# A change to a kernel

A Trainium2 kernel in raw Bass. Each change is traced through the code before it is run; then its result is given, and at the end why.

## The inputs

From the reference program:

~~~python
kernel_name = 'mk_conv_attn_hybrid_d2_conv_nchw256_r4_ddac19'
~~~

The reference program's inputs, by name, type and shape:

~~~text
x: float32 [4, 64, 56, 56]
L0_conv_w1c: float32 [32, 64]
L0_conv_b1c: float32 [32]
L0_conv_w2c: float32 [32, 64]
L0_conv_b2c: float32 [32]
L0_conv_w3c: float32 [64, 64]
L0_conv_b3c: float32 [64]
L0_conv_bn1_g: float32 [32]
L0_conv_bn1_b: float32 [32]
L0_conv_bn1_m: float32 [32]
L0_conv_bn1_v: float32 [32]
L0_conv_cw1: float32 [32, 32]
L0_conv_bn2_g: float32 [32]
L0_conv_bn2_b: float32 [32]
L0_conv_bn2_m: float32 [32]
L0_conv_bn2_v: float32 [32]
L0_conv_cw2: float32 [8, 32]
L0_conv_cw2_b: float32 [8]
L1_attn_att_w: float32 [192]
L1_attn_z_w: float32 [64, 128]
L1_attn_z_b: float32 [64]
L1_attn_r_w: float32 [64, 128]
L1_attn_r_b: float32 [64]
L1_attn_f_w: float32 [64, 128]
L1_attn_f_b: float32 [64]
L1_ffn_Wg: float32 [64, 8]
L1_ffn_bg: float32 [8]
L1_ffn_W1: float32 [8, 64, 256]
L1_ffn_b1: float32 [8, 256]
L1_ffn_W2: float32 [8, 256, 64]
L1_ffn_b2: float32 [8, 64]
~~~

## The kernel

This version passes the check below. Parts that the changes do not touch are left out, as marked.

~~~python
from contextlib import ExitStack
import numpy as np
import concourse.bass as bass
from concourse import mybir
F32 = mybir.dt.float32
F16 = mybir.dt.float16
ALU = mybir.AluOpType
ACT = mybir.ActivationFunctionType
AX = mybir.AxisListType
B, C, H, W = 4, 64, 56, 56
PIX = H * W
PAIRS = B // 2
# ... lines 13 to 18 left out
CH = ROWS * W
NCH = H // ROWS
# ... lines 21 to 25 left out
BANK = 512
# ... lines 27 to 41 left out
def conv_prepare(nc, x, consts, tok_c, cst, tok, x1, x2p, x3st, x3_dram, x3_sent):
    with ExitStack() as ctx:
        def sb(name, shape, dt=F32):
            return ctx.enter_context(nc.sbuf_tensor(name, shape, dt))
        def sem(name):
            return ctx.enter_context(nc.semaphore(name))
# ... lines 48 to 59 left out
        psx = ctx.enter_context(nc.psum_tensor("cp_psx", [128, 2, 4, BANK], F32))
# ... lines 61 to 80 left out
        def mat(name, i=0, n=128):
            a = CONV_COLS[name][0] + i * n
            return cst[:, a:a + n]
        with nc.Block() as block:
            @block.sync
            def _(sp):
# ... lines 87 to 90 left out
                sp.dma_start(tok[:, :], tok_c).then_inc(tok_in, 16)
# ... lines 92 to 104 left out
            def _(v):
# ... lines 106 to 124 left out
                v.tensor_scalar(cwt[:, :], mat("cw1"), tmp[:, 1:2], None, ALU.mult).then_inc(bn_ready, 1)
                v.wait_ge(cw_turned, 1)
                v.tensor_copy(mat("cw1"), psx[:, 1, 0, 0:128]).then_inc(cw_copied, 1)
# ... lines 128 to 143 left out
                for t in range(PAIRS):
                    v.tensor_scalar(xn[:, t, :], xin[:, t, :], gm[:, t, 0:1], rstd[:, t:t + 1],
                                    ALU.subtract, ALU.mult).then_inc(xn_ready, 1)
# ... lines 147 to 161 left out
            def _(act):
# ... lines 163 to 165 left out
                for k in range(NCH):
                    act.wait_ge(conv_done, k + 1)
                    ps = psx[:, k % 2, :, 0:CH]
# ... lines 169 to 179 left out
            def _(pe):
                pe.wait_ge(c_in, 16)
                pe.wait_ge(bn_ready, 1)
                pe.transpose(psx[:, 1, 0, 0:128], cwt[:, :], mat("ident")).then_inc(cw_turned, 1)
# ... lines 184 to 200 left out
def conv_main(nc, x, cst, front, win, x3_dram, x3_sent, conv_out, tres_in, last_in):
    with ExitStack() as ctx:
        def sb(name, shape, dt=F32):
            return ctx.enter_context(nc.sbuf_tensor(name, shape, dt))
        def psum(name, shape):
            return ctx.enter_context(nc.psum_tensor(name, shape, F32))
        def sem(name):
            return ctx.enter_context(nc.semaphore(name))
# ... lines 209 to 216 left out
        rden = sb("cm_rden", [128, CH])
# ... lines 218 to 236 left out
        den_done = sem("cm_den_done")
        den_out = sem("cm_den_out")
        rden_done = sem("cm_rden_done")
# ... lines 240 to 244 left out
        SHIFT_D, EXP_D, SUM_D = 2, 3, 4
        HALVES = 2 * STEPS
        def mat(name, n=128):
            a = CONV_COLS[name][0]
            return cst[:, a:a + n]
# ... lines 250 to 261 left out
        tres, xa = tokens_of_front(front), second_window(win)
# ... lines 263 to 267 left out
        with nc.Block() as block:
            @block.sync
            def _(sp):
                sp.sem_inc(out_free, 1)
                sp.wait_ge(x3_sent, 64)
                def body(i, par, known):
# ... lines 274 to 289 left out
                    if known == NCH:
                        sp.wait_ge(sub_done, NCH * STEPS)
                        sp.wait_ge(prod_done, (NCH - 1) * HALVES)
                        for t in range(PAIRS):
                            fetch(t, slice(0, PIX - CH), tres_in[t])
                            sp.dma_start(xa[:, t, :], x[2 * t:2 * t + 2].rearrange("b c h w -> (b c) (h w)")) \
                                .then_inc(tres_in[t], 16)
# ... lines 297 to 307 left out
            def _(v):
# ... lines 309 to 346 left out
                def product(c, par, k, known_c):
# ... lines 348 to 353 left out
                    for hs in range(2):
# ... lines 355 to 359 left out
                        v.tensor_tensor(prod[:, hs, :, :].rearrange("p s (r c) -> p s r c", c=W), wv,
                                        ev.rearrange("p s (r c) -> p s r c", c=W), ALU.mult).then_inc(prod_done, 1)
                def window_count(c, par, known_c):
                    return 64 * (c // 2 + 1) if known_c is not None else (c - par) * 32 + 64
                def output(c):
                    v.wait_ge(den_out, c + 1)
                    v.reciprocal(rden[:, :], rden[:, :]).then_inc(rden_done, 1)
                    v.wait_ge(rden_done, c + 1)
                    v.tensor_tensor(cout[:, :, :], cout[:, :, :], rden[:, :].unsqueeze(1).broadcast_to([128, 2, CH]),
                                    ALU.mult).then_inc(out_done, 1)
# ... lines 370 to 390 left out
            def _(act):
# ... lines 392 to 415 left out
                def body(i, par, known):
                    for j in range(STEPS):
# ... lines 418 to 423 left out
                        if j == SUM_D + 1 and (known is None or known >= 2):
                            act.wait_ge(den_done, i - 1)
                            act.copy(rden[:, :], ps_lg[:, 0:CH]).then_inc(den_out, 1)
# ... lines 427 to 440 left out
            def _(pe):
# ... lines 442 to 452 left out
                def logits(c, par, k, known_c, den_chunk):
                    if not (known_c == 0 and k == 0):
                        pe.wait_ge(logit_out, c * STEPS + k)
                    if den_chunk is not None:
                        pe.wait_ge(acc_out, den_chunk + 1)
                        pe.matmul(ps_lg[:, 0:CH], mat("tap_sum_all"), dsum[:, :], start=True,
                                  stop=True).then_inc(den_done, 1)
# ... lines 460 to 483 left out
                def body(i, par, known):
                    for j in range(STEPS):
# ... lines 486 to 488 left out
                        den = i - 2 if j == SUM_D + 1 and (known is None or known >= 2) else None
# ... lines 490 to 492 left out
                        elif den is not None:
                            pe.wait_ge(acc_out, den + 1)
                            pe.matmul(ps_lg[:, 0:CH], mat("tap_sum_all"), dsum[:, :], start=True,
                                      stop=True).then_inc(den_done, 1)
# ... lines 497 to 501 left out
NT = -(-PIX // TT)
# ... lines 503 to 507 left out
EP = E // 2
BACK = 13
# ... lines 510 to 516 stand in the diff
TVEC = {n: i for i, n in enumerate(["keep", "one", "wa", "wb", "wc", "bz", "br", "bf"])}
def tokens_of_front(front):
    return front[:, 0:PAIRS * PIX].rearrange("p (t n) -> p t n", t=PAIRS)
def second_window(win):
    return win[:, 1, :, :].rearrange("p s n -> p (s n)")[:, 0:PAIRS * PIX].rearrange("p (t n) -> p t n", t=PAIRS)
def columns_of(k):
    return slice(k * CH, (k + 1) * CH) if isinstance(k, int) else bass.ds(k * CH, CH)
def column_of(k):
    return slice(k, k + 1) if isinstance(k, int) else bass.ds(k, 1)
def tile_tokens(n):
# ... lines 527 to 533 stand in the diff
        def psum(name, shape):
            return ctx.enter_context(nc.psum_tensor(name, shape, F32))
        def sem(name):
            return ctx.enter_context(nc.semaphore(name))
# ... lines 538 to 544 stand in the diff
        mpart = sb("at_mpart", [NORM, QT, NCH])
        mtop = sb("at_mtop", [NORM, QT])
# ... lines 547 to 552 stand in the diff
        mhalf = sb("at_mhalf", [128, 2 * NT])
        flat = attn[:, :, :].rearrange("p b n -> p (b n)")
        sq = [flat[:, t * NT * 128:(t + 1) * NT * 128].rearrange("p (n c) -> p n c", c=128) for t in range(PAIRS)]
        hi = [attn[:, B - PAIRS + t, :].bitcast(F16)[:, 0:PIX] for t in range(PAIRS)]
        lo = [attn[:, B - PAIRS + t, :].bitcast(F16)[:, PIX:2 * PIX] for t in range(PAIRS)]
        ps_s = psum("at_ps_s", [128, 2, 2, BANK])
        ps_m = psum("at_ps_m", [128, 2, BANK])
        ps_a = psum("at_ps_a", [128, 2, BANK])
        SL = (NT + 1) // 2
# ... lines 562 to 576 left out
        ready = sem("at_ready")
        chain = sem("at_chain")
        split = sem("at_split")
        spread = [sem(f"at_spread{t}") for t in range(PAIRS)]
# ... lines 581 to 584 left out
        rough_max = sem("at_rough_max")
        top_done = sem("at_top_done")
# ... lines 587 to 595 stand in the diff
            return tok[:, a:a + n]
        def vec(name):
            a = TOK_COLS["tvec"][0] + TVEC[name]
            return tok[:, a:a + 1]
        def tiles(s):
            return range(2 * s, min(NT, 2 * s + 2))
        def prob_of(s):
            return prob_last[:, :].unsqueeze(1) if s == SL - 1 else prob[:, s % NP, :, :]
        def steps(eng, body):
            assert NCH % 2 == 1
            for b in range(B):
                body(b, 0, b * NCH, b % 2)
                body(b, 1, b * NCH + 1, (b + 1) % 2)
                with eng.Fori(0, (NCH - 3) // 2) as pair:
# ... lines 610 to 613 left out
        def before(b, q, n):
            return (b - 1, NCH + q - n) if isinstance(q, int) and q < n else (b, q - n)
        def first_bank(k):
            return ps_s[:, k % 4 // 2, k % 2, 0:CH]
        with nc.Block() as block:
            @block.sync
            def _(sp):
# ... lines 621 to 638 stand in the diff
                pool.memset(mhalf[:, :], -0.5).then_inc(mhalf_set, 1)
                pool.wait_ge(mhalf_set, 1)
# ... lines 641 to 644 left out
            def _(pe):
                def turn(t, g):
                    if t * NG + g >= 2:
                        pe.wait_ge(turned_out, t * NG + g - 1)
                    for n in group_tiles(g):
                        w = tile_tokens(n)
                        ins = pe.transpose(ps_m[0:w, (t * NG + g) % 2, (n % GROUP) * 128:(n % GROUP) * 128 + 128],
                                           tres[:, t, n * TT:n * TT + w], mat("ident"))
# ... lines 653 to 664 left out
                def rough_scores(b, q, i, par, e):
                    a, kb = divmod(e, NCH)
                    if e >= 2:
                        pe.wait_ge(rough_max, i * RO + e - 1)
                    elif e == 0 and not (b == 0 and isinstance(q, int) and q == 0):
                        pe.wait_ge(top_half, i)
# ... lines 671 to 676 left out
                def scores(m, k, n, par, s, a):
                    if a == 0 and s < SL - 1 and not (isinstance(n, int) and n == 0 and s < 2):
                        pe.wait_ge(exp_done, n * SL + s - 1)
# ... lines 680 to 684 left out
                    if a == len(tiles(s)) - 1:
                        ins.then_inc(score_done, 1)
                def sums(m, n, par, s, a):
                    if a == 0:
                        if s == 0 and not (isinstance(n, int) and n == 0):
                            pe.wait_ge(attn_out, n)
                        pe.wait_ge(exp_done, n * SL + s + 1)
# ... lines 692 to 698 left out
                pe.matmul(ps_s[:, 0, 1, 0:1], mat("drop"), vec("wb"), start=True, stop=True).then_inc(folded, 1)
# ... lines 700 to 703 left out
                pe.wait_ge(ready, 1)
                for t in range(PAIRS):
# ... lines 706 to 708 left out
                    if t == 0:
                        pe.wait_ge(back_out, NG)
                        for k in range(NCH):
                            if k >= 4:
                                pe.wait_ge(vl_done, k - 3)
# ... lines 714 to 719 stand in the diff
                    late = before(b, q, 2)[0]
                    attend = step != (0, 0)
                    if step == (0, 1):
                        pe.wait_ge(vl_done, NCH)
                        pe.wait_ge(back_out, PAIRS * NG)
                    if step == (PAIRS, 0):
                        pe.wait_ge(spread[1], 64)
                    for s in range(SL):
                        rough = [e for e in range(PER_SLOT * s, PER_SLOT * (s + 1)) if e < RO and b < B]
                        for a in range(2):
                            if attend and s >= LAG and a < len(tiles(s - LAG)):
                                sums(m, i - 1, 1 - par, s - LAG, a)
                            elif attend and s < LAG and step != (0, 1) and a < len(tiles(SL - LAG + s)):
                                sums(late, i - 2, par, SL - LAG + s, a)
                            if a == 0 and rough:
                                rough_scores(b, q, i, par, rough[0])
                        for a in range(2):
                            if attend and a < len(tiles(s)):
                                if s == 0 and a == 0:
                                    pe.wait_ge(top_in, i * 16)
# ... lines 740 to 745 stand in the diff
                                         mat("ident")[0:NORM, 0:NORM]).then_inc(top_turned, 1)
                        if s == PROJECT_AT and b < B - 1:
                            pe.wait_ge(rough_max, i * RO + RO - 1)
                            project(b + 1, q, ps_m[:, par, 0:CH])
                steps(pe, body)
# ... lines 751 to 756 stand in the diff
                    act.wait_ge(v_done, u + 1)
                    act.activation(vh[:, b, columns_of(k)], bank, ACT.Identity,
                                   bias=vbias[:, :]).then_inc(vh_done, 1)
                def body(b, q, i, par):
                    step = (b, q) if isinstance(q, int) else None
                    if step == (0, 0):
                        first_half(1)
                    if step == (0, 1):
                        act.wait_ge(ready, 2)
                    for s in range(SL):
                        if step != (0, 0):
                            n = i - 1
                            act.wait_ge(score_done, n * SL + s + 1)
                            if s == SL - 1 and step != (0, 1):
                                act.wait_ge(sum_done, n * SL)
                            elif NP <= s < SL - 1:
                                act.wait_ge(sum_done, n * SL + s - NP + 1)
                            elif s < NP and step != (0, 1):
                                act.wait_ge(sum_done, n * SL + s - NP)
# ... lines 776 to 787 left out
                def square(t):
                    act.wait_ge(centred, t + 1)
                    act.activation(sq[t], xT[:, t, :, :], ACT.Square).then_inc(squared, 1)
                def turn_back_out(t, g):
# ... lines 792 to 794 left out
                    act.copy(xhat[:, t, tiles[0] * TT:tiles[0] * TT + n],
                             ps_a[:, (t * NG + g) % 2, 0:n]).then_inc(back_out, 1)
# ... lines 797 to 809 left out
                act.wait_ge(ready, 1)
# ... lines 811 to 816 left out
            def _(v):
# ... lines 818 to 829 left out
                def add(t):
                    v.wait_ge(tres_in[t], 32)
                    early, late = slice(0, PIX - CH), slice(PIX - CH, PIX)
                    v.tensor_tensor(tres[:, t, early], tres[:, t, early], xa[:, t, early], ALU.add)
                    v.wait_ge(last_in[t], 16)
                    v.tensor_tensor(tres[:, t, late], tres[:, t, late], xa[:, t, late], ALU.add).then_inc(added, 1)
# ... lines 836 to 842 left out
                def variance(t):
                    v.wait_ge(squared, t + 1)
                    link(v.tensor_reduce(var[:, t, :], sq[t].rearrange("p n (i c) -> p (n i) c", i=2), AX.X, ALU.add))
                    v.tensor_scalar(var[:, t, :], var[:, t, :], 1.0 / C, EPS, ALU.mult, ALU.add).then_inc(var_done, 1)
                def normalize(t):
                    v.wait_ge(rstd_done, t + 1)
                    v.tensor_tensor(rows(t), rows(t), rstd[:, t, :].unsqueeze(2).broadcast_to([128, 2 * NT, C]),
                                    ALU.mult).then_inc(normed, 1)
                def second_half(t):
                    v.wait_ge(hi_done, t + 1)
                    v.scalar_tensor_tensor(out=lo[t], in0=xhat[:, t, :], scalar=vec("keep"), in1=hi[t],
                                           op0=ALU.mult, op1=ALU.subtract).then_inc(split, 1)
                def ones(t):
                    v.wait_ge(back, (t + 1) * NG)
                    for c in (C - 1, 2 * C - 1):
                        v.memset(xT[:, t, 0:NT - 1, c], 1.0)
                        ins = v.memset(xT[0:LAST, t, NT - 1:NT, c], 1.0)
                    return ins
                for t in range(PAIRS):
                    link(v.memset(xT[LAST:128, t, NT - 1, :], 0.0))
                v.memset(prob_last[:, :], 0.0).then_inc(attn_out, 1)
# ... lines 864 to 867 left out
                        ins = v.tensor_scalar(proj[part, i, 64 * d:64 * d + 64], mat("drop")[part, 0:64],
                                              vec("wc")[part], None, ALU.mult)
                link(ins)
                for i in range(2):
                    part = slice(64 * i, 64 * i + 64)
                    v.tensor_copy(proj[part, i, 63:64], vec("wa")[part])
                v.wait_ge(folded, 1)
                v.tensor_copy(wa[:, :], ps_s[:, 0, 0, 0:3 * C])
                v.tensor_copy(vbias[:, :], ps_s[:, 0, 1, 0:1]).then_inc(ready, 1)
# ... lines 877 to 885 left out
                normalize(1)
                second_half(0)
# ... lines 888 to 896 stand in the diff
                        if b < B:
                            v.wait_ge(rough_done, i * RO + e + 1)
                            v.tensor_reduce(mpart[:, e // NCH, e % NCH:e % NCH + 1], ps_m[0:NORM, (e + par) % 2, 0:CH],
# ... lines 900 to 908 stand in the diff
                        v.wait_ge(top_turned, i + 1)
# ... lines 910 to 920 stand in the diff
        def sem(name):
            return ctx.enter_context(nc.semaphore(name))
# ... lines 923 to 926 left out
        HP2 = HT // EP
        ffn = sb("ffn", [128, FFN_N])
# ... lines 929 to 935 stand in the diff
        rstd = sb("ge_rstd", [128, R])
        mhalf = sb("ge_mhalf", [128, R])
# ... lines 938 to 946 left out
        ps = ctx.enter_context(nc.psum_tensor("ge_ps", [128, 8, BANK], F32))
        g3 = hid[:, 0:6, :].rearrange("p (g j) n -> p g j n", j=3)
        own = [attn[:, 2 * t:2 * t + 2, :].rearrange("p b n -> p (b n)") for t in range(PAIRS)]
# ... lines 950 to 953 left out
        ps_o, ps_w, ps_t, ps_n = ps[:, 2:4], ps[:, 4], ps[:, 5], ps[:, 6:8]
        def hidden_banks(b):
            return (0, 1) if b == 0 else (0, 1, 6, 7)
# ... lines 957 to 967 stand in the diff
        dve = sem("ge_dve")
        wt_zero = sem("ge_wt_zero")
# ... lines 970 to 999 left out
        def mat(name, i=0, n=128):
            cols, tile = (FFN_COLS, ffn) if name in FFN_COLS else (TOK_COLS, tok)
            a = cols[name][0] + i * n
            return tile[:, a:a + n]
        def vec(name):
            a = TOK_COLS["tvec"][0] + TVEC[name]
            return tok[:, a:a + 1]
        def rows(t):
            return xT[:, t, :, :].rearrange("p n (i c) -> p (n i) c", i=2)
# ... lines 1009 to 1016 stand in the diff
            for k in range(NCH):
                body(0, k, k, (0, k - 1) if k else None)
            for b in range(1, B):
                body(b, 0, b * NCH, (b - 1, NCH - 1))
                with eng.Fori(0, NCH // 2) as pair:
                    for i in (1, 2):
                        k = pair * 2 + i
                        body(b, k, b * NCH + k, (b, pair * 2 + i - 1))
        with nc.Block() as block:
# ... lines 1026 to 1033 stand in the diff
                        part_i = slice(64 * i, 64 * i + 64)
                        sp.dma_start(own16[t][0:64, i, :], hi[t][part_i, :]).then_inc(stacked[t], 16)
                        sp.dma_start(own16[t][64:128, i, :], lo[t][part_i, :]).then_inc(stacked[t], 16)
                def body(b, k, u, before):
                    sp.wait_ge(res_done, u + 1)
                    i = b % 2
                    sp.dma_start(bass.AP(tensor=out.tensor, offset=b * C * PIX + k * CH, ap=[[PIX, C], [1, CH]]),
                                 tres[64 * i:64 * i + 64, b // 2, columns_of(k)]).then_inc(sent, 16)
                units(sp, body)
# ... lines 1043 to 1064 stand in the diff
                        pe.matmul(ps[64 * i:64 * i + 64, n % 4, 0:CH], mat("wx", 2 * j + i, C), xhat[:, t, at],
                                  start=True, stop=False, tile_position=(0, 64 * i))
                    for i in range(2):
                        ins = pe.matmul(ps[64 * i:64 * i + 64, n % 4, 0:CH], wa[:, j * C:(j + 1) * C],
                                        attn[:, 2 * t + i, at], start=False, stop=True, tile_position=(0, 64 * i))
# ... lines 1070 to 1091 left out
                def logits(t):
                    pe.wait_ge(back_out, (t + 1) * NG)
                    for n in range(NT):
                        w = tile_tokens(n)
                        ins = pe.matmul(ps_n[0:w, 1, 16 * n:16 * n + 16], xhat[:, t, n * TT:n * TT + w],
                                        mat("wg", 0, 2 * E), start=True, stop=True)
                    ins.then_inc(logits_done, 1)
                def turn_weights(t, g):
# ... lines 1100 to 1102 left out
                    for n in group_tiles(g):
                        w = tile_tokens(n)
                        ins = pe.transpose(ps_n[0:16, g % 2, n % GROUP * TT:n % GROUP * TT + w],
# ... lines 1106 to 1126 stand in the diff
                    gate(1, i // 3, i % 3)
                    if i < 2:
# ... lines 1129 to 1134 stand in the diff
                def aside(k, j):
                    if k == 0 and j % 2 == 0 and j // 2 < NG:
# ... lines 1137 to 1145 left out
                def outer(j, u, before):
# ... lines 1147 to 1189 left out
                def fold(b, u):
# ... lines 1191 to 1202 left out
            def _(act):
# ... lines 1204 to 1211 left out
                def turn_out(t, g):
# ... lines 1213 to 1215 left out
                    act.copy(xT[0:w, t, tiles[0]:tiles[-1] + 1, :].rearrange("p n c -> p (n c)"),
                             ps_n[0:w, g % 2, 0:128 * len(tiles)]).then_inc(turned_out, 1)
                def square(t):
                    act.wait_ge(centred, t + 1)
                    act.activation(sq[t], xT[:, t, :, :], ACT.Square).then_inc(squared, 1)
                def turn_back_out(t, g):
                    at, n = tokens_of(g)
                    act.wait_ge(back, t * NG + g + 1)
                    act.copy(xhat[:, t, at:at + n], ps_n[:, g % 2, 0:n]).then_inc(back_out, 1)
                def first_half(t):
                    act.wait_ge(back_out, (t + 1) * NG)
                    act.copy(hi[t], xhat[:, t, :]).then_inc(hi_done, 1)
# ... lines 1228 to 1230 left out
                act.wait_ge(ffn_in, 16)
                act.copy(w1h[:, :], mat("w1", 0, E * HID)).then_inc(cast, 1)
                act.copy(spread16[:, :], mat("spread", 0, 2 * EP * 128)).then_inc(cast, 1)
# ... lines 1234 to 1260 left out
                def body(b, k, u, before):
                    for j in range(HT):
                        n = order(j // HP2)[j % HP2][0]
                        act.wait_ge(h_done, u * HT + j + 1)
                        if before or j >= NHB:
                            act.wait_ge(o_done, u * EP + j // HP2 - 1)
                        act.activation(hid[:, j % NHB, :], ps[:, hidden_bank(b, j), 0:CH], ACT.Gelu,
                                       bias=mat("b1", n, 1)).then_inc(gelu_done, 1)
# ... lines 1269 to 1273 left out
            def _(v):
                n_dve = [0]
                def link(ins):
# ... lines 1277 to 1287 stand in the diff
                    z, r, f = (g3[:, g % 2, j, :] for j in range(3))
                    v.wait_ge(in_t[t], 16)
                    v.wait_ge(tanh_done, 3 * (g + 1))
                    v.scalar_tensor_tensor(out=r, in0=r, scalar=1.0, in1=xhat[:, t, at], op0=ALU.add, op1=ALU.mult)
                    link(v.scalar_tensor_tensor(out=f, in0=f, scalar=1.0, in1=z, op0=ALU.add, op1=ALU.mult))
                    link(v.tensor_tensor(r, r, f, ALU.add))
                    v.scalar_tensor_tensor(out=tres[:, t, at], in0=r, scalar=0.5, in1=tres[:, t, at],
                                           op0=ALU.mult, op1=ALU.add).then_inc(used, 1)
                def means(t):
                    v.wait_ge(turned_out, NG * (t + 1))
                    link(v.tensor_reduce(mean[:, :], rows(t), AX.X, ALU.add))
                    link(v.tensor_scalar(mean[:, :], mean[:, :], 1.0 / C, None, ALU.mult))
                def centre(t):
                    v.tensor_tensor(rows(t), rows(t), mean[:, :].unsqueeze(2).broadcast_to([128, R, C]),
                                    ALU.subtract).then_inc(centred, 1)
                def variance(t):
                    v.wait_ge(squared, t + 1)
                    link(v.tensor_reduce(var[:, :], sq[t].rearrange("p n (i c) -> p (n i) c", i=2), AX.X, ALU.add))
                    v.tensor_scalar(var[:, :], var[:, :], 1.0 / C, EPS, ALU.mult, ALU.add).then_inc(var_done, 1)
                def normalize(t):
                    v.wait_ge(rstd_done, t + 1)
                    v.tensor_tensor(rows(t), rows(t), rstd[:, :].unsqueeze(2).broadcast_to([128, R, C]),
                                    ALU.mult).then_inc(normed, 1)
                def second_half(t):
                    v.wait_ge(hi_done, t + 1)
                    v.tensor_tensor(lo[t], xhat[:, t, :], hi[t], ALU.subtract).then_inc(split, 1)
# ... lines 1314 to 1338 left out
                def weights(t):
                    v.wait_ge(exp_done, t + 1)
                    link(v.tensor_scalar(best[:, 3, :], best[:, 2, :], 1.0, None, ALU.add))
                    link(v.reciprocal(best[:, 0, :], best[:, 3, :]))
                    link(v.tensor_tensor(best[:, 1, :], best[:, 2, :], best[:, 0, :], ALU.mult))
                    v.tensor_tensor(one1[:, :, :], one1[:, :, :], wide_best(0), ALU.mult)
                    link(v.tensor_tensor(eq[:, :, :], eq[:, :, :], wide_best(1), ALU.mult))
                    v.tensor_tensor(lg[:, :, :], one1[:, :, :], eq[:, :, :], ALU.add).then_inc(w_done, 1)
                def weights_out(t, g):
                    at, n = tokens_of(g)
                    v.wait_ge(w_turned, t * NG + g + 1)
                    src = ps_n[0:16, g % 2, 0:n]
                    link(v.tensor_copy(wt[0:16, t, at:at + n], src))
                    v.tensor_tensor(wt[32:48, t, at:at + n], src, wt[0:16, t, at:at + n],
# ... lines 1353 to 1370 stand in the diff
                        v.tensor_tensor(w1l[:, :], mat("w1", 0, E * HID), w1h[:, :], ALU.subtract).then_inc(w1l_done, 1)
                residual_of_gates(1, 0)
# ... lines 1373 to 1411 left out
                def body(b, k, u, before):
                    for ep in range(EP):
# ... lines 1414 to 1423 left out
                        v.scalar_tensor_tensor(out=part[:, ep, :], in0=ps_o[:, ep % 2, 0:CH], scalar=mat("b2", ep, 1),
                                               in1=wide[:, :], op0=ALU.add,
                                               op1=ALU.mult).then_inc(part_done, 1)
# ... lines 1427 to 1458 left out
def token_constants(w):
    f = np.float32
    tok = np.zeros((128, TOK_N), f)
    ffn = np.zeros((128, FFN_N), f)
    def put(name, a, i=0):
        cols, out = (FFN_COLS, ffn) if name in FFN_COLS else (TOK_COLS, tok)
        at = cols[name][0] + i * a.shape[1]
        out[:a.shape[0], at:at + a.shape[1]] = a
    put("ident", np.eye(128, dtype=f))
    drop = np.eye(C, dtype=f)
    drop[C - 1, :] = -1.0
    drop[C - 1, C - 1] = 0.0
    put("drop", np.tile(drop, (2, 2)))
    for j, n in enumerate(("z", "r", "f")):
        g = w[f"L1_attn_{n}_w"]
        m = np.zeros((2, C, 2, C), f)
        for i in range(2):
# ... lines 1476 to 1482 stand in the diff
    put("w1", np.tile(w["L1_ffn_W1"].transpose(1, 0, 2).reshape(C, E * HID), (2, 1)))
    put("w2", w["L1_ffn_W2"].reshape(HT, 128, C).transpose(1, 0, 2).reshape(128, HT * C))
    put("b1", w["L1_ffn_b1"].reshape(HT, 128).T)
    put("b2", w["L1_ffn_b2"].reshape(EP, 2 * C).T)
    m = np.zeros((2, C, 2, E), f)
# ... lines 1488 to 1490 left out
    put("bg", np.tile(w["L1_ffn_bg"], (128, 2)))
    put("rank", np.tile(np.arange(E, 0, -1, dtype=f), (128, 2)))
    m = np.zeros((128, 2, EP, 2, C), f)
# ... lines 1494 to 1502 left out
    v[:, TVEC["wa"]] = np.tile(a[:C], 2)
# ... lines 1504 to 1507 left out
    put("tvec", v)
    return tok, ffn
def build(nc, x, conv_c, tok_c, ffn_c, out):
    x3_dram = nc.dram_tensor("x3_dram", (B * NH, SP, STAGE), F32).ap()
    conv_out = nc.dram_tensor("conv_out", (B, C, PIX), F32).ap()
    t1_dram = nc.dram_tensor("t1_dram", (PAIRS, 128, PIX), F32).ap()
    with ExitStack() as whole:
        def sb(name, shape):
            return whole.enter_context(nc.sbuf_tensor(name, shape, F32))
        def sems(name, n):
            return [whole.enter_context(nc.semaphore(f"{name}{i}")) for i in range(n)]
        front = sb("front", [128, PIX + PADDED])
        win = sb("win", [128, 2, SP, WIN])
        tok = sb("tok", [128, TOK_N])
# ... lines 1522 to 1527 stand in the diff
            x3st = win_flat[:, 0:2 * STAGE].rearrange("p (s n) -> p s n", s=2)
            conv_prepare(nc, x, conv_c, tok_c, cst, tok, front[:, 0:PIX], front[:, PIX:PIX + PADDED], x3st, x3_dram,
                         x3_sent)
            conv_main(nc, x, cst, front, win, x3_dram, x3_sent, conv_out, tres_in, last_in)
        tres = tokens_of_front(front)
        xT = win_flat[:, 0:PAIRS * NT * 128].rearrange("p (t n c) -> p t n c", t=PAIRS, c=128)
        xhat = second_window(win)
# ... lines 1535 to 1542 stand in the diff
    def put(name, a, i=0):
        at = CONV_COLS[name][0] + i * a.shape[1]
        out[:, at:at + a.shape[1]] = a
    for name, src in (("w1", w["L0_conv_w1c"]), ("w2", w["L0_conv_w2c"])):
        for t in range(PAIRS):
            m = np.zeros((2, C, B, CR), f)
# ... lines 1549 to 1552 left out
    for s in range(2):
        for t in range(PAIRS):
            m = np.zeros((2, C, B, 4, NH), f)
# ... lines 1556 to 1584 left out
def kernel(**inputs):
# ... lines 1586 to 1588 left out
    tok_c, ffn_c = token_constants(w)
# ... lines 1590 to 1596 left out
~~~

## The check

Each version is built for the chip and then run in the instruction-level simulator with its race detector on. The run must end, and the outputs must be finite and agree with the reference within bounds. A version can fail by a data race, a semaphore race, a deadlock, NaN or inf, wrong values, a read of memory that it has not written, or a refusal by the build. The simulator fills memory that was never written with NaN and refuses most reads of bytes that still belong to an earlier tile. The race detector takes semaphore waits and drains, with what follows from them, as order. Queue order serves between TensorE's matmuls and transposes, except in the row-tile case below; on another engine it does not order a compute instruction's write after an earlier compute instruction's read, whatever the distance. It also counts as data races, when nothing orders them, two engines on one PSUM bank and 32-partition quadrant, reads included; two matmuls from different row tiles of one tiling mode into one bank and quadrant; and two Pool instructions in which different Q7 cores both read or both write the same 16 partitions, the cores being counted from each operand's start partition. A wait on an engine's compute instruction covers its earlier compute instructions. Most reads of SBUF or PSUM bytes last written under another tensor's name are refused, padding included.

## Change 1, to the kernel above

~~~diff
--- before.py
+++ after.py
@@ -510,7 +510,7 @@
 NORM = 112
 NN = PIX // NORM
 TOK_COLS, TOK_N = columns([
-    ("ident", 128), ("drop", 128), ("wx", 3 * 128), ("wa", 3 * C), ("den", 1), ("fold", C), ("tvec", 12)])
+    ("ident", 128), ("drop", 128), ("wx", 3 * 128), ("wa", 3 * C), ("den", 128), ("fold", C), ("tvec", 12)])
 FFN_COLS, FFN_N = columns([
     ("w1", E * HID), ("w2", HT * C), ("b1", HT), ("b2", EP), ("wg", 2 * E), ("bg", 2 * E), ("rank", 2 * E),
     ("spread", 2 * EP * 128)])
@@ -527,7 +527,7 @@
     return TT if n < NT - 1 else LAST
 def group_tiles(g):
     return range(GROUP * g, min(NT, GROUP * (g + 1)))
-def attention(nc, tok, tres, xa, xhat, xT, xs, vh, vl, wa, attn, tres_in, last_in, t1_dram):
+def attention(nc, tok, tres, xa, xhat, xT, xs, vh, vl, wa, attn, tres_in, last_in, t1_dram, in_t):
     with ExitStack() as ctx:
         def sb(name, shape, dt=F32):
             return ctx.enter_context(nc.sbuf_tensor(name, shape, dt))
@@ -538,7 +538,7 @@
         QT = CH // NORM
         RO = QT * NCH
         PER_SLOT = 3
-        TURN_AT, PROJECT_AT = 10, 11
+        DEN_AT, TURN_AT, PROJECT_AT = 5, 10, 11
         NP = 3
         prob = sb("at_prob", [128, NP, 2, CH])
         prob_last = sb("at_prob_last", [128, CH])
@@ -547,6 +547,7 @@
         mrow = sb("at_mrow", [QT, NORM], F16)
         proj = sb("at_proj", [128, 2, 128])
         vbias = sb("at_vbias", [128, 1])
+        rden = sb("at_rden", [128, CH])
         mean = sb("at_mean", [128, PAIRS, 2 * NT])
         var = sb("at_var", [128, PAIRS, 2 * NT])
         rstd = sb("at_rstd", [128, PAIRS, 2 * NT])
@@ -587,9 +588,12 @@
         top_turned = sem("at_top_turned")
         top_half = sem("at_top_half")
         top_in = sem("at_top_in")
+        divided = sem("at_divided")
         score_done = sem("at_score_done")
         exp_done = sem("at_exp_done")
         sum_done = sem("at_sum_done")
+        sums_out = sem("at_sums_out")
+        den_done = sem("at_den_done")
         attn_out = sem("at_attn_out")
         def mat(name, i=0, n=128):
             a = TOK_COLS[name][0] + i * n
@@ -621,18 +625,27 @@
                 for t in range(PAIRS):
                     sp.wait_ge(added, t + 1)
                     sp.dma_start(t1_dram[t], tres[:, t, :]).then_inc(stored[t], 16)
-                for t in range(PAIRS):
+                def stack(t):
                     sp.wait_ge(stored[t], 16)
                     sp.wait_ge(split, t + 1)
                     for i in range(2):
                         part = slice(64 * i, 64 * i + 64)
                         sp.dma_start(xs[0:64, 2 * t + i, :], hi[t][part, :]).then_inc(spread[t], 16)
                         sp.dma_start(xs[64:128, 2 * t + i, :], lo[t][part, :]).then_inc(spread[t], 16)
+                def maxima(b, q):
+                    sp.wait_ge(top_half, q + (b * NCH + 1))
+                    sp.dma_start(vh[127:128, b, columns_of(q)].rearrange("p (a t) -> p a t", t=NORM),
+                                 mrow[:, :]).then_inc(top_in, 16)
+                stack(0)
                 for b in range(B):
-                    with sp.Fori(0, NCH) as q:
-                        sp.wait_ge(top_half, q + (b * NCH + 1))
-                        sp.dma_start(vh[127:128, b, columns_of(q)].rearrange("p (a t) -> p a t", t=NORM),
-                                     mrow[:, :]).then_inc(top_in, 16)
+                    maxima(b, 0)
+                    if b == 0:
+                        stack(1)
+                    if b == B - 1:
+                        sp.wait_ge(score_done, 2 * NCH * SL)
+                        sp.dma_start(tres[:, 0, :], t1_dram[0]).then_inc(in_t[0], 16)
+                    with sp.Fori(1, NCH) as q:
+                        maxima(b, q)
                 sp.wait_ge(top_in, 16 * B * NCH)
             @block.gpsimd
             def _(pool):
@@ -714,6 +727,10 @@
                             project(0, k, first_bank(k))
                 pe.wait_ge(spread[0], 64)
                 pe.wait_ge(vh_done, NCH)
+                def denominators(m, k, n, par):
+                    pe.wait_ge(sums_out, n + 1)
+                    pe.matmul(ps_a[:, par, 0:CH], mat("den"), attn[:, m, columns_of(k)], start=True,
+                              stop=True).then_inc(den_done, 1)
                 def body(b, q, i, par):
                     step = (b, q) if isinstance(q, int) else None
                     m, k = before(b, q, 1)
@@ -740,6 +757,8 @@
                                 scores(m, k, i - 1, 1 - par, s, a)
                             if a + 1 < len(rough):
                                 rough_scores(b, q, i, par, rough[a + 1])
+                        if s == DEN_AT and step not in ((0, 0), (0, 1)):
+                            denominators(*before(b, q, 2), i - 2, par)
                         if s == TURN_AT and b < B:
                             pe.wait_ge(top_done, i + 1)
                             pe.transpose(ps_m[0:QT, 1 - par, 0:NORM], mtop[:, :],
@@ -751,6 +770,7 @@
                 for s in range(SL - LAG, SL):
                     for a in range(len(tiles(s))):
                         sums(B - 1, B * NCH - 1, 1 - B % 2, s, a)
+                denominators(B - 1, NCH - 1, B * NCH - 1, 1 - B % 2)
             @block.scalar
             def _(act):
                 def query_half(b, k, u, bank):
@@ -888,9 +908,19 @@
                 for k in range(NCH):
                     query_rest(0, k, k, first_bank(k))
                 ones(0)
+                ones(1).then_inc(ready, 1)
                 def block_out(m, k, n, par):
                     v.wait_ge(sum_done, n * SL + SL)
-                    v.tensor_copy(attn[:, m, columns_of(k)], ps_a[:, par, 0:CH]).then_inc(attn_out, 1)
+                    v.tensor_copy(attn[:, m, columns_of(k)], ps_a[:, par, 0:CH]).then_inc(sums_out, 1)
+                def divide(m, k, n, par):
+                    v.wait_ge(den_done, n + 1)
+                    if not (isinstance(n, int) and n == 0):
+                        v.wait_ge(divided, n)
+                    v.reciprocal(rden[:, :], ps_a[:, par, 0:CH]).then_inc(attn_out, 1)
+                def multiply(m, k, n):
+                    v.wait_ge(attn_out, n + 2)
+                    v.tensor_tensor(attn[:, m, columns_of(k)], attn[:, m, columns_of(k)], rden[:, :],
+                                    ALU.mult).then_inc(divided, 1)
                 def body(b, q, i, par):
                     step = (b, q) if isinstance(q, int) else None
                     for e in range(RO):
@@ -900,9 +930,8 @@
                                             AX.X, ALU.max).then_inc(rough_max, 1)
                         if e == PER_SLOT * LAG and step not in ((0, 0), (0, 1)):
                             block_out(*before(b, q, 2), i - 2, par)
-                        if e == RO // 2 and step == (0, 0):
+                        if e == RO // 2 and step == (0, 1):
                             second_half(1)
-                            ones(1).then_inc(ready, 1)
                     if b < B:
                         v.wait_ge(rough_max, i * RO + RO)
                         v.tensor_reduce(mtop[:, :], mpart[:, :, :], AX.X, ALU.max).then_inc(top_done, 1)
@@ -910,11 +939,19 @@
                         if step != (0, 0):
                             v.wait_ge(top_in, i * 16)
                         v.tensor_copy(mrow[:, :], ps_m[0:QT, 1 - par, 0:NORM]).then_inc(top_half, 1)
+                    divides = step not in ((0, 0), (0, 1))
+                    if divides:
+                        divide(*before(b, q, 2), i - 2, par)
                     if b < B - 1:
                         query_rest(b + 1, q, i + NCH, ps_m[:, par, 0:CH])
+                    if divides:
+                        multiply(*before(b, q, 2), i - 2)
                 steps(v, body)
-                block_out(B - 1, NCH - 1, B * NCH - 1, 1 - B % 2)
-def gates_and_experts(nc, tok, ffn_c, wa, xhat, xT, attn, tres, t1_dram, out):
+                last = (B - 1, NCH - 1, B * NCH - 1)
+                block_out(*last, 1 - B % 2)
+                divide(*last, 1 - B % 2)
+                multiply(*last)
+def gates_and_experts(nc, tok, ffn_c, wa, xhat, xT, attn, tres, in_t, t1_dram, out):
     with ExitStack() as ctx:
         def sb(name, shape, dt=F32):
             return ctx.enter_context(nc.sbuf_tensor(name, shape, dt))
@@ -929,7 +966,6 @@
         w1h = sb("w1h", [128, E * HID], F16)
         w1l = sb("w1l", [128, E * HID], F16)
         wt = sb("wt", [128, PAIRS, PIX], F16)
-        rden = sb("ge_rden", [NORM, B, NN])
         hb = sb("ge_hb", [128, 2])
         mean = sb("ge_mean", [128, R])
         var = sb("ge_var", [128, R])
@@ -957,11 +993,6 @@
         def hidden_bank(b, j):
             return hidden_banks(b)[j % len(hidden_banks(b))]
         ffn_in = sem("ge_ffn_in")
-        in_t = [sem(f"ge_in_t{t}") for t in range(PAIRS)]
-        den_done = sem("ge_den_done")
-        rden_done = sem("ge_rden_done")
-        spread_done = sem("ge_spread_done")
-        attn_done = sem("ge_attn_done")
         gate_done = sem("ge_gate_done")
         tanh_done = sem("ge_tanh_done")
         used = sem("ge_used")
@@ -1009,8 +1040,6 @@
         def tokens_of(g):
             tiles = group_tiles(g)
             return tiles[0] * TT, sum(tile_tokens(n) for n in tiles)
-        def turn_of(b, k):
-            return (b // 2 * NCH + k) * 2 + b % 2
         def order(ep):
             return [((2 * ep + a) * 2 + h, a, h) for h in range(2) for a in range(2)]
         def units(eng, body):
@@ -1026,8 +1055,7 @@
             @block.sync
             def _(sp):
                 sp.dma_start(ffn[:, :], ffn_c).then_inc(ffn_in, 16)
-                for t in range(PAIRS):
-                    sp.dma_start(tres[:, t, :], t1_dram[t]).then_inc(in_t[t], 16)
+                sp.dma_start(tres[:, 1, :], t1_dram[1]).then_inc(in_t[1], 16)
                 for t in range(PAIRS):
                     sp.wait_ge(split, t + 1)
                     for i in range(2):
@@ -1043,22 +1071,9 @@
                 sp.wait_ge(sent, 16 * UNITS)
             @block.tensor
             def _(pe):
-                def spread(b, k):
-                    g = turn_of(b, k)
-                    pe.wait_ge(rden_done, b + 1)
-                    if g >= 2:
-                        pe.wait_ge(attn_done, g - 1)
-                    for a in range(CH // NORM):
-                        n = k * (CH // NORM) + a
-                        ins = pe.transpose(ps[:, 4 + g % 2, a * NORM:(a + 1) * NORM],
-                                           rden[:, b, n:n + 1].broadcast_to([NORM, 128]),
-                                           mat("ident")[0:NORM, 0:NORM])
-                    ins.then_inc(spread_done, 1)
                 def gate(t, k, j):
                     n = (t * NCH + k) * 3 + j
                     at = columns_of(k)
-                    if j == 0:
-                        pe.wait_ge(attn_done, turn_of(2 * t + 1, k) + 1)
                     if n >= 4:
                         pe.wait_ge(tanh_done, n - 3)
                     for i in range(2):
@@ -1106,21 +1121,9 @@
                                            lg[0:w, 2 * n:2 * n + 2, :].rearrange("p r e -> p (r e)"),
                                            mat("ident")[0:w, 0:w])
                     ins.then_inc(w_turned, 1)
-                for b in range(B):
-                    for n in range(NN):
-                        ins = pe.matmul(ps_n[0:NORM, 0, b * NN + n:b * NN + n + 1],
-                                        attn[:, b, n * NORM:(n + 1) * NORM], mat("den", 0, 1), start=True, stop=True)
-                ins.then_inc(den_done, 1)
-                for k in range(NCH):
-                    spread(0, k)
-                    spread(1, k)
-                pe.wait_ge(ffn_in, 16)
-                pe.wait_ge(rden_done, B)
                 for k in range(NCH):
                     for j in range(3):
                         gate(0, k, j)
-                    spread(2, k)
-                    spread(3, k)
                     if k >= 2:
                         turn(0, k - 2)
                 for i in range(3 * NCH):
@@ -1129,6 +1132,7 @@
                         turn(0, NG - 2 + i)
                     if BACK <= i < BACK + NG:
                         turn_back(0, i - BACK)
+                pe.wait_ge(ffn_in, 16)
                 logits(0)
                 for g in range(NG):
                     turn_weights(0, g)
@@ -1277,11 +1281,6 @@
                     n_dve[0] += 1
                     ins.then_inc(dve, 1)
                     v.wait_ge(dve, n_dve[0])
-                def weigh(b, k):
-                    g = turn_of(b, k)
-                    v.wait_ge(spread_done, g + 1)
-                    v.tensor_tensor(attn[:, b, columns_of(k)], attn[:, b, columns_of(k)], ps[:, 4 + g % 2, 0:CH],
-                                    ALU.mult).then_inc(attn_done, 1)
                 def residual_of_gates(t, k):
                     g = t * NCH + k
                     at = columns_of(k)
@@ -1353,18 +1352,10 @@
                                     ALU.subtract).then_inc(w_out, 1)
                 a = TOK_COLS["tvec"][0] + TVEC["br"]
                 link(v.tensor_scalar(hb[:, :], tok[:, a:a + 2], 0.5, None, ALU.mult))
-                v.wait_ge(den_done, 1)
-                for b in range(B):
-                    v.reciprocal(rden[:, b, :], ps_n[0:NORM, 0, b * NN:(b + 1) * NN]).then_inc(rden_done, 1)
                 v.memset(lg[:, :, :], 0.0)
                 for t in range(PAIRS):
                     v.memset(xT[LAST:128, t, NT - 1, :], 0.0)
                 for k in range(NCH):
-                    weigh(0, k)
-                    weigh(1, k)
-                for k in range(NCH):
-                    weigh(2, k)
-                    weigh(3, k)
                     residual_of_gates(0, k)
                     if k == 2:
                         v.wait_ge(cast, 1)
@@ -1476,7 +1467,7 @@
             m[i, :, i, :] = g[:, :C].T
         put("wx", m.reshape(128, 128), j)
         put("wa", np.ascontiguousarray(g[:, C:].T), j)
-    den = np.zeros((128, 1), f)
+    den = np.zeros((128, 128), f)
     den[C - 1] = den[2 * C - 1] = 1.0
     put("den", den)
     put("fold", np.tile(np.eye(C, dtype=f), (2, 1)))
@@ -1522,6 +1513,7 @@
         wa = sb("wa", [128, 3 * C])
         x3_sent, = sems("x3_sent", 1)
         tres_in = sems("tres_in", PAIRS)
+        in_t = sems("in_t", PAIRS)
         last_in = sems("last_in", PAIRS)
         win_flat = win[:, :, :, :].rearrange("p a s n -> p (a s n)")
         with nc.sbuf_tensor("cst", [128, CONV_N], F32) as cst:
@@ -1535,8 +1527,8 @@
         with nc.sbuf_tensor("attn", [128, B, PIX], F32) as attn:
             with nc.sbuf_tensor("vh", [128, B, PIX], F16) as vh, nc.sbuf_tensor("vl", [128, B, PIX], F16) as vl:
                 xs = tres.rearrange("p t n -> p (t n)").bitcast(F16).rearrange("p (b n) -> p b n", b=B)
-                attention(nc, tok, tres, xhat, xhat, xT, xs, vh, vl, wa, attn, tres_in, last_in, t1_dram)
-            gates_and_experts(nc, tok, ffn_c, wa, xhat, xT, attn, tres, t1_dram, out)
+                attention(nc, tok, tres, xhat, xhat, xT, xs, vh, vl, wa, attn, tres_in, last_in, t1_dram, in_t)
+            gates_and_experts(nc, tok, ffn_c, wa, xhat, xT, attn, tres, in_t, t1_dram, out)
 def conv_constants(w):
     f = np.float32
     out = np.zeros((128, CONV_N), f)
~~~

### Trace

**Step 1, the hunks in order.**
- `TOK_COLS`: `den` grows from 1 to 128 columns, so `tok` gains 508 B per partition.
- `attention` takes `in_t`, adds `DEN_AT = 5` and `rden` ([128, CH], SBUF), and adds semaphores `divided`, `sums_out`, `den_done`.
- SP: stacking becomes `stack(t)`, and `stack(1)` moves after `maxima(0, 0)`. The load of `tres[:, 0]` moves here, behind `score_done`.
- PE: `denominators` writes `ps_a[:, par]`, in slot 5 and once after the steps.
- DVE: `ones(1)` moves before the steps and `second_half(1)` to step (0, 1). `block_out` increments `sums_out`. `divide` and `multiply` are new.
- `gates_and_experts`: `rden`, its semaphores, `spread`, `weigh`, the one-column matmuls and reciprocals go. `wait_ge(attn_done, ...)` leaves `gate`, and the PE `ffn_in` wait moves to before `logits(0)`.
- Constants: `den` is 128 wide. `build`: `in_t` is allocated outside both functions.

**Step 2, constant and operands.** `den[C - 1] = den[2 * C - 1] = 1.0` fills rows 63 and 127. The matmul computes `lhsT.T @ rhs`, so every output partition gets attn[63] + attn[127], the sum that one column gave before. Stationary is 128x128 and moving is `attn[:, m, columns_of(k)]`, CH wide, which fits one bank as the existing `0:CH` matmuls do. The reciprocal has one PSUM input, and the multiply reads two SBUF operands from partition 0. `put` takes its offset from `a.shape[1]` with i = 0. All are legal.

**Step 3, counts on `attn_out`.** The `prob_last` memset gives 1. The reciprocal of block n gives n + 2, which is what `multiply` waits for. `sums` of block n waits for `attn_out >= n`, so the reciprocal of n - 2 is done.
- n = 0: skipped, because n is an int there.
- n = 2: waits for 2, the reciprocal of block 0, last reader of bank 0.
- last n = B*NCH - 1: waits for the reciprocal of n - 2, which DVE issues in the step before.

The bank is therefore free when `sums` starts it again. Parity agrees: `sums(late, i - 2, par, ...)`, `block_out` and `denominators` use `par`; the last block uses `1 - B % 2`, and NCH is odd.

**Step 4, can PE and DVE collide in `ps_a`?** `block_out` reads the bank and increments `sums_out`; PE waits for n + 1 before writing; DVE waits for `den_done >= n + 1` before reading. The sums of i - 1 use bank 1 - par. One bank has one user at each point.

**Step 5, attn and `rden` on DVE.** The copy writes attn, PE reads it, and `den_done` returns to DVE, so `multiply` is ordered after both copy and matmul. `rden` is read after `wait_ge(attn_out, n + 2)`. Rewriting it waits `divided >= n`, the multiply of n - 1. For i = 2 the value is 0 and holds at once; for the final block, multiply n - 1 ran in the extra step. No same-engine hazard is left to queue order.

**Step 6, does slot 5 deadlock?** PE waits for a copy that DVE issues at `e == PER_SLOT * LAG`. `LAG` is in left-out lines. By slot 5, PE has issued rough scores up to e = 17 (`rough` covers 3s to 3s + 2), enough for any LAG up to 5. Above 5, the existing three-deep `prob` ring would already stall: `scores` of s needs exp s - 2, which needs the sums of s - 5, issued in slot s - 5 + LAG. DVE's `divide` stands after `top_turned`, slot 10, later than slot 5. PE's next need, `attn_out` in the following step, comes after that. No cycle.

**Step 7, `ones(1)` and `second_half(1)`.** `ones(1)` waits for `back >= 2 * NG`. PE lines 706-708 are left out, but the PE loop over t ends before its body, and DVE has by then issued `normalize(1)` and all `query_rest(0, k)`. `ready` reaches 2 as before. `second_half(1)` needs `hi_done` 2, from ACT's step (0, 0). SP blocks in `stack(1)` after `maxima(0, 0)` has sent `top_in` 16, all that PE step (0, 1) needs. DVE at e = RO // 2 needs only rough scores of that step. SP then goes on to `maxima(0, 1)`. PE waits for `spread[1] >= 64` only at (2, 0). Closed.

**Step 8, early reload of `tres[:, 0]`.** `xs` is `tres` as F16 in four parts; t = 0 holds b = 0 and 1. `score_done >= 2 * NCH * SL` means that every score of those two is complete; their rough scores precede them on PE, and a wait on an engine's compute instruction covers its earlier compute instructions. Stacking writes are covered through `spread[0]`, the DRAM source through `stored[0]`. Scores of b = 2, 3 read the other half. DVE waits for `in_t[0] >= 16` before using it. At b = 3 the wait is already reachable, since `top_half` 3*NCH + 1 implies step 3*NCH.

**Step 9, `gates_and_experts` without its waits.** The old first matmuls read attn without a wait, so the block boundary already ordered DVE's attn writes before PE; `gate` relies on the same boundary. `wx`, `wa` and `ident` do not come from `ffn`; `wg` is read after the moved wait. DVE's `w1` read is behind `cast`, itself behind ACT's `ffn_in`. Its `bg` and `rank` uses are in left-out lines; the logits they would follow come after PE's wait. The `xT` and `lg` memsets precede `used` increments that gate `turn`.

**Step 10, what else did `attn_done` order?** `hb` is written by `link(v.tensor_scalar(hb[:, :], ...))`. Formerly the chain DVE, `attn_done`, PE, `gate_done`, ACT also put it before the first tanh. That chain is gone for the first groups. Does ACT wait for `hb` directly? ACT's tanh lines and the lines right after its two copies are left out, so this cannot be decided. The `link` increments `dve` although no printed following DVE instruction reads `hb`, which fits a direct ACT wait. If that wait is missing, this is a data race.

**Step 11, space.** Growth in attention is 508 + 4*CH bytes, while `rden` in the gates goes away. `SP` and `WIN` are left out, so the total cannot be formed.

**Step 12, weighing.** No printed line fails. The riskiest new access is the matmul into `ps_a[:, par]`, closed by `pe.wait_ge(sums_out, n + 1)` and by the move of the `attn_out` increment to the reciprocal. The remaining doubt is the ordering of `hb` before ACT's first tanh, then SBUF space. The forecast is a pass, with a data race as the main alternative.

Verdict before the run: it passes the check (chance of passing: 70 in 100).

### Result

The version passed the check.

## Why change 1 passed

A near version deadlocked:

~~~text
DeadlockException: Deadlock detected!
simulate(): machine quiescent with 55 timeline(s) still parked — deadlock:
  core 0 I-11192: parked on SemWait { wait: SyncWait { sync_type: semaphore, id: 171, ant_name: Some("at_rough_done"), wait_mode: sem_ge_imm, wait_value: Some(30), wait_reg: None }, receive_overhead_ns: 7 }
  core 0 I-13264: parked on SemWait { wait: SyncWait { sync_type: semaphore, id: 96, ant_name: Some("barrier_Pool_Activation_PE_DVE_SP_gather"), wait_mode: sem_ge_imm, wait_value: Some(4), wait_reg: None }, receive_overhead_ns: 8 }
[cut]
~~~

From that version to this one:

~~~diff
--- before.py
+++ after.py
@@ -626,5 +626,5 @@
                     sp.wait_ge(added, t + 1)
                     sp.dma_start(t1_dram[t], tres[:, t, :]).then_inc(stored[t], 16)
-                for t in range(PAIRS):
+                def stack(t):
                     sp.wait_ge(stored[t], 16)
                     sp.wait_ge(split, t + 1)
@@ -633,12 +633,18 @@
                         sp.dma_start(xs[0:64, 2 * t + i, :], hi[t][part, :]).then_inc(spread[t], 16)
                         sp.dma_start(xs[64:128, 2 * t + i, :], lo[t][part, :]).then_inc(spread[t], 16)
+                def maxima(b, q):
+                    sp.wait_ge(top_half, q + (b * NCH + 1))
+                    sp.dma_start(vh[127:128, b, columns_of(q)].rearrange("p (a t) -> p a t", t=NORM),
+                                 mrow[:, :]).then_inc(top_in, 16)
+                stack(0)
                 for b in range(B):
+                    maxima(b, 0)
+                    if b == 0:
+                        stack(1)
                     if b == B - 1:
                         sp.wait_ge(score_done, 2 * NCH * SL)
                         sp.dma_start(tres[:, 0, :], t1_dram[0]).then_inc(in_t[0], 16)
-                    with sp.Fori(0, NCH) as q:
-                        sp.wait_ge(top_half, q + (b * NCH + 1))
-                        sp.dma_start(vh[127:128, b, columns_of(q)].rearrange("p (a t) -> p a t", t=NORM),
-                                     mrow[:, :]).then_inc(top_in, 16)
+                    with sp.Fori(1, NCH) as q:
+                        maxima(b, q)
                 sp.wait_ge(top_in, 16 * B * NCH)
             @block.gpsimd
~~~

The easiest place to break is SP's order around pair 1. `second_half(1)` now runs in DVE's step (0, 1) at `e == RO // 2`. RO is QT * NCH = PIX / NORM = 3136 / 112 = 28, so that is e = 14 of step 1. The passing SP calls `maxima(b, 0)` and only then `if b == 0: stack(1)`, so the DMA that brings `top_in` to 16 is issued before SP waits for `split` 2.

The near version stacks both pairs first. SP then waits for `split >= 2` and never sends the first maxima. In step (0, 1) PE issues `rough[0]`, then stops at `pe.wait_ge(top_in, i * 16)`, value 16. `rough_done` stays at 28 + 1 = 29. DVE waits for i * RO + e + 1 = 28 + 1 + 1 = 30 at e = 1, exactly the printed `at_rough_done` value. It never reaches e = 14, so `split` stays 1. The cycle is SP, PE, DVE, SP. The barrier line is likely an engine waiting at the block's end.

The rule comes from the code: each queue waits in its own order, so a send must precede a wait that depends on it. The near version would likely hang on a chip as well (not run).

The trace in hindsight. The forecast was right. Step 7 decided it: it puts `maxima(0, 0)` before `stack(1)`. One phrase there is false: DVE at e = RO // 2 "needs only rough scores of that step". Rough score 14 is issued in PE slot 4, behind `top_in` 16 and, from slot 2, behind `exp_done`. ACT's exponentials follow `act.wait_ge(ready, 2)`, so `ones(1).then_inc(ready, 1)` could not have moved to e = 14 of step (0, 1) together with `second_half(1)`, and its place before the steps avoids that cycle; step 7 records `ready` reaching 2 but not this dependence.

Steps 6, 7, 9, 10 and 11 touch left-out lines: `LAG`, PE's transposes, the `bg` and `rank` uses, ACT's tanh and the space total. The pass settles, for this checker, the doubts over `hb`, the `bg` and `rank` reads, and space. It does not settle those over `hb`, `bg` and `rank` for the chip.

To carry over. When work that produces a semaphore is moved later into a loop, follow every engine that waits for it and check that what it sends to earlier trips, or to the same trip ahead of that work, is issued before that wait. Count the first trips through all the queues, including the exponential and `ready` waits.
